# A change to a kernel

A Trainium2 kernel in raw Bass. Each change is traced through the code before it is run; then its result is given, and at the end why.

## The inputs

From the reference program:

~~~python
kernel_name = 'mk_adj_resnorm_d2_adj_r2_0a1044'
~~~

The reference program's inputs, by name, type and shape:

~~~text
x: float32 [128, 128, 128]
adj: float32 [128, 128]
L0_gnn_Wg0: float32 [128, 128]
L0_gnn_bg0: float32 [128]
L0_gnn_Wg1: float32 [128, 128]
L0_gnn_bg1: float32 [128]
L0_gnn_Wih: float32 [4, 512, 128]
L0_gnn_Whh: float32 [4, 512, 128]
L0_gnn_bih: float32 [4, 512]
L0_gnn_bhh: float32 [4, 512]
L1_gnn_W: float32 [3, 128, 128]
L1_gnn_bias: float32 [128]
~~~

## The kernel

This version passes the check below. Lines that stand in the diff are not repeated here, as marked.

~~~python
import concourse.bass as bass
from concourse import mybir
from contextlib import ExitStack
B, T, D = 128, 128, 128
LEVELS = 4
CB = 16
CHUNKS = B // CB
CT = CB * T
STREAMS = 2
SB = CB // STREAMS
BANK = 512
# ... lines 12 to 64 stand in the diff
def adds(stage):
# ... lines 66 to 75 stand in the diff
        self.start = before.end() if before else dict.fromkeys(NAMES, 0)
        self.before = before
        self.through = []
        now = dict(self.start)
        for stage in stages:
            for name, n in adds(stage).items():
# ... lines 82 to 93 stand in the diff
    segs.append(Segment(body(True, True), CHUNKS - 2, 1, segs[-1]))
    segs.append(Segment(body(False, True), 1, CHUNKS - 1, segs[-1]))
    segs.append(Segment(EPILOGUE, 1, CHUNKS, segs[-1]))
    return segs
def build(nc, x, adj_t, w_ih, w_hh, b_ih, b_hh, wg0, bg0, wg1, bg1, w_l1, b_l1, out):
    fp32, fp16 = mybir.dt.float32, mybir.dt.float16
    ALU, ACT = mybir.AluOpType, mybir.ActivationFunctionType
    segments = make_segments()
    ctx = ExitStack()
    with ctx:
        def sb(name, shape, dt=fp32):
            return ctx.enter_context(nc.sbuf_tensor(name, shape, dt))
        def sem(name):
            return ctx.enter_context(nc.semaphore(name))
        adj_sb = sb("adj_sb", [T, T])
        adj3 = sb("adj3", [T, 3, T])
        wg0_sb = sb("wg0_sb", [D, D])
        wg1_sb = sb("wg1_sb", [D, D])
        wl1_sb = sb("wl1_sb", [D, 3, D])
        wih_sb = sb("wih_sb", [D, LEVELS, 4, D])
        whh_sb = sb("whh_sb", [D, LEVELS - 1, 4, D])
        wih_hi = sb("wih_hi", [D, LEVELS - 1, 4, D], fp16)
        wih_lo = sb("wih_lo", [D, LEVELS - 1, 4, D], fp16)
        whh_hi = sb("whh_hi", [D, LEVELS - 1, 4, D], fp16)
        whh_lo = sb("whh_lo", [D, LEVELS - 1, 4, D], fp16)
        bih_sb = sb("bih_sb", [D, LEVELS, 4])
        bhh_sb = sb("bhh_sb", [D, LEVELS, 4])
        gate_bias = sb("gate_bias", [D, LEVELS, 4])
        bg0_rows = sb("bg0_rows", [T, D])
        bg1_rows = sb("bg1_rows", [T, D])
        bl1_rows = sb("bl1_rows", [T, D])
        bias1 = sb("bias1", [D, T])
        neg_bias1 = sb("neg_bias1", [D, T])
        bias2 = sb("bias2", [T, D])
        ident = sb("ident", [D, D], fp16)
        minus_half = sb("minus_half", [T, CB])
        xg = sb("xg", [T, CB, D])
        xr = sb("xr", [T, CB, D])
        z = sb("z", [D, CB, T])
        h1 = sb("h1", [D, CB, T])
        y = sb("y", [T, CB, D])
        h2 = sb("h2", [D, CB, T])
        h_hi = sb("h_hi", [D, CB, T], fp16)
        h_lo = sb("h_lo", [D, CB, T], fp16)
        u = sb("u", [T, CB, D])
        xn = sb("xn", [T, CB, D])
        r = sb("r", [T, CB, D])
        zk = sb("zk", [D, CB, 3, T])
        v = sb("v", [T, CB, D])
        stats = sb("stats", [T, CB, 6])
        mean = sb("mean", [T, CB])
        diff = sb("diff", [T, CB])
        var = sb("var", [T, CB])
        rstd = sb("rstd", [T, CB])
        shift = sb("shift", [T, CB])
        gate = [[sb(f"gate{n}_{g}", [D, BANK]) for g in range(4)] for n in range(2)]
        tanh_c = [sb(f"tanh_c{n}", [D, BANK]) for n in range(2)]
        h_new = [sb(f"h_new{n}", [D, BANK]) for n in range(2)]
# ... lines 152 to 158 stand in the diff
        masks_made = sem("masks_made")
        split_done = sem("split_done")
        bias_ps = sem("bias_ps")
        bias_made = sem("bias_made")
# ... lines 163 to 176 stand in the diff
                    for k, stage in enumerate(seg.stages):
                        run(seg, None, k, stage)
                else:
                    with eng.Fori(0, seg.turns) as n:
                        for k, stage in enumerate(seg.stages):
# ... lines 182 to 187 stand in the diff
            _, p, s, stream, part = stage
            if p == 1:
                b0 = stream * SB + part * (BANK // T)
                return arr[:, b0:b0 + BANK // T, :]
            n = T // p
            part_of = arr[:, stream * SB:(stream + 1) * SB, 0:n * p]
            return part_of.rearrange("h b (w s) -> h b w s", s=p)[:, :, :, s]
        def shaped(ap, stage):
            return ap[:, 0:windows(stage)].rearrange("h (b w) -> h b w", w=T // stage[1])
        block = ctx.enter_context(nc.Block())
        @block.sync
        def _(sp):
            for dst, src in ((adj_sb[:, :], adj_t), (wg0_sb[:, :], wg0), (bg0_rows[:, :], bg0),
                             (wg1_sb[:, :], wg1), (bg1_rows[:, :], bg1)):
                sp.dma_start(dst, src).then_inc(w_loaded, 16)
            def run(seg, n, k, stage):
                chunk = seg.chunk if n is None else n + seg.chunk
                if stage == ("loadx",):
                    ahead = 0 if seg is segments[0] else 1
                    if ahead:
                        sp.wait_ge(S["z_ready"], value(seg, n, "z_ready"))
                    sp.dma_start(xg[:, :, :], x[:, bass.ds((chunk + ahead) * CB, CB), :]
                                 ).then_inc(S["xg_loaded"], 16)
                elif stage == ("loadr",):
# ... lines 212 to 218 stand in the diff
            first = segments[0]
            run(first, None, 0, first.stages[0])
            for dst, src in ((wih_sb[:, :, :, :], w_ih), (bih_sb[:, :, :], b_ih), (bhh_sb[:, :, :], b_hh),
                             (whh_sb[:, :, :, :], w_hh), (wl1_sb[:, :, :], w_l1), (bl1_rows[:, :], b_l1)):
                sp.dma_start(dst, src).then_inc(more_loaded, 16)
            for seg in segments[1:]:
                if seg.turns == 1:
                    for k, stage in enumerate(seg.stages):
                        run(seg, None, k, stage)
                else:
                    with sp.Fori(0, seg.turns) as n:
                        for k, stage in enumerate(seg.stages):
                            run(seg, n, k, stage)
            sp.wait_ge(S["stored"], segments[-1].end()["stored"])
        FIRST_LOADS, MORE_LOADS = 5 * 16, 6 * 16
        @block.gpsimd
        def _(pool):
            nc.gpsimd.memset(ident[:, :], 0.0).then_inc(masks_made, 1)
            nc.gpsimd.memset(minus_half[:, :], -0.5).then_inc(masks_made, 1)
            pool.wait_ge(masks_made, 1)
            nc.gpsimd.affine_select(out=ident[:, :], in_=ident[:, :], compare_op=ALU.not_equal, fill=1.0,
                                    base=0, pattern=[[-1, D]], channel_multiplier=1).then_inc(masks_made, 1)
            pool.wait_ge(w_loaded, FIRST_LOADS)
            for part, (op, sign) in enumerate(((ALU.is_equal, 1), (ALU.is_gt, 1), (ALU.is_gt, -1))):
                nc.gpsimd.affine_select(out=adj3[:, part, :], in_=adj_sb[:, :], compare_op=op, fill=0.0,
                                        base=0, pattern=[[-sign, T]],
# ... lines 245 to 251 stand in the diff
            pool.wait_ge(masks_made, 6)
            walk(pool, run)
        @block.scalar
        def _(act):
            def run(seg, n, k, stage):
# ... lines 257 to 295 stand in the diff
            act.wait_ge(split_done, 6)
            walk(act, run)
# ... lines 298 to 307 stand in the diff
            nc.vector.tensor_tensor(out=gate_bias[:, :, :], in0=bih_sb[:, :, :], in1=bhh_sb[:, :, :],
                                    op=ALU.add).then_inc(split_done, 1)
            pairs = ((wih_sb[:, 1:LEVELS, :, :], wih_hi, wih_lo), (whh_sb[:, :, :, :], whh_hi, whh_lo))
            flat = "k p g n -> k (p g n)"
            for w, hi, lo in pairs:
                nc.vector.tensor_scalar(hi[:, :, :, :].rearrange(flat), w.rearrange(flat), WSCALE, None,
                                        ALU.mult).then_inc(split_done, 1)
            dve.wait_ge(split_done, 3)
            for w, hi, lo in pairs:
                nc.vector.scalar_tensor_tensor(out=lo[:, :, :, :].rearrange(flat), in0=w.rearrange(flat),
                                               scalar=WSCALE, in1=hi[:, :, :, :].rearrange(flat),
                                               op0=ALU.mult, op1=ALU.subtract).then_inc(split_done, 1)
            dve.wait_ge(split_done, 5)
            nc.vector.memset(mean[:, :], 0.0).then_inc(split_done, 1)
            dve.wait_ge(split_done, 6)
            def variances(seg, n, k):
                base = value(seg, n, "dve_order", k) - 5
                count = [0]
                def link(ins, wait=True):
                    count[0] += 1
                    ins.then_inc(S["dve_order"], 1)
                    if wait:
                        dve.wait_ge(S["dve_order"], base + count[0])
                dve.wait_ge(S["stats_ready"], value(seg, n, "stats_ready", k))
                even, odd = stats[:, :, 1], stats[:, :, 4]
                link(nc.vector.tensor_tensor(out=diff[:, :], in0=even, in1=odd, op=ALU.subtract), False)
                link(nc.vector.tensor_tensor(out=mean[:, :], in0=even, in1=odd, op=ALU.add), False)
                link(nc.vector.tensor_tensor(out=var[:, :], in0=stats[:, :, 2], in1=stats[:, :, 5], op=ALU.add))
                link(nc.vector.tensor_tensor(out=diff[:, :], in0=diff[:, :], in1=diff[:, :], op=ALU.mult), False)
                link(nc.vector.tensor_scalar(var[:, :], var[:, :], 1.0 / D, EPS, ALU.mult, ALU.add))
                nc.vector.scalar_tensor_tensor(out=var[:, :], in0=diff[:, :], scalar=0.25, in1=var[:, :],
# ... lines 339 to 364 stand in the diff
                    dve.wait_ge(S[name], value(seg, n, name, k))
                    for b in range(4 * stage[1], 4 * stage[1] + 4):
                        last = nc.vector.bn_stats(stats[:, b, :], src[:, b, :])
# ... lines 368 to 379 stand in the diff
                elif kind == "O":
                    b0 = stage[1] * SB
# ... lines 382 to 396 stand in the diff
                    if kind == "H":
                        pass
                    elif s == 0:
                        nc.vector.tensor_tensor(out=c, in0=g_[GI], in1=g_[GG], op=ALU.mult).then_inc(S["c_ready"], 1)
                    else:
                        nc.vector.tensor_tensor(out=g_[GG], in0=g_[GI], in1=g_[GG],
                                                op=ALU.mult).then_inc(S["dve_order"], 1)
                        dve.wait_ge(S["acts"], acts - 1)
                        nc.vector.tensor_tensor(out=c, in0=g_[GF], in1=c, op=ALU.mult).then_inc(S["dve_order"], 1)
                        dve.wait_ge(S["dve_order"], order)
                        nc.vector.tensor_tensor(out=c, in0=c, in1=g_[GG], op=ALU.add).then_inc(S["c_ready"], 1)
                    if kind == "L":
                        return
                    last_step = s == p - 1
                    if last_step:
                        hi, lo = positions(h_hi, stage), positions(h_lo, stage)
                    else:
                        hi, lo = shaped(prev_hi[stream], stage), shaped(prev_lo[stream], stage)
                    dve.wait_ge(S["acts"], acts)
                    dve.wait_ge(S["tanhc"], value(seg, n, "tanhc", k))
                    nc.vector.tensor_tensor(out=h, in0=g_[GO], in1=tc, op=ALU.mult).then_inc(S["dve_order"], 1)
                    dve.wait_ge(S["dve_order"], order - 1)
                    h = shaped(h_new[unit], stage)
                    nc.vector.tensor_copy(hi, h).then_inc(S["dve_order"], 1)
                    dve.wait_ge(S["dve_order"], order)
                    nc.vector.tensor_tensor(out=lo, in0=h, in1=hi, op=ALU.subtract).then_inc(S["h_done"], 1)
            walk(dve, run)
# ... lines 424 to 522 stand in the diff
                                             stop=True).then_inc(S["gates"], 1)
            pe.wait_ge(masks_made, 6)
            pe.wait_ge(split_done, 6)
            pe.wait_ge(more_loaded, MORE_LOADS)
            walk(pe, run)
def kernel(**inputs):
    import numpy as np
    import concourse.bacc as bacc
    from concourse.bass_utils import run_bass_kernel_spmd
    def f(a):
        return np.asarray(a)
    ih, hh = f(inputs["L0_gnn_Wih"]), f(inputs["L0_gnn_Whh"])
    rows = lambda a: np.broadcast_to(f(a)[None, :], (T, D))
    arrays = {
        "x": f(inputs["x"]).transpose(1, 0, 2),
        "adj_t": f(inputs["adj"]).T,
        "w_ih": ih.reshape(LEVELS, 4, D, D).transpose(3, 0, 1, 2),
        "w_hh": hh.reshape(LEVELS, 4, D, D)[1:].transpose(3, 0, 1, 2),
        "b_ih": f(inputs["L0_gnn_bih"]).reshape(LEVELS, 4, D).transpose(2, 0, 1),
        "b_hh": f(inputs["L0_gnn_bhh"]).reshape(LEVELS, 4, D).transpose(2, 0, 1),
        "wg0": f(inputs["L0_gnn_Wg0"]),
        "bg0": rows(inputs["L0_gnn_bg0"]),
        "wg1": f(inputs["L0_gnn_Wg1"]),
        "bg1": rows(inputs["L0_gnn_bg1"]),
        "w_l1": f(inputs["L1_gnn_W"]).transpose(1, 0, 2),
        "b_l1": rows(inputs["L1_gnn_bias"]),
    }
    nc = bacc.Bacc("TRN2", target_bir_lowering=False, num_devices=1)
    feeds, aps = {}, []
    for name, a in arrays.items():
        feeds[name] = np.ascontiguousarray(a)
        aps.append(nc.dram_tensor(name, a.shape, mybir.dt.float32, kind="ExternalInput").ap())
    out = nc.dram_tensor("out", (T, B, D), mybir.dt.float32, kind="ExternalOutput").ap()
    build(nc, *aps, out)
    got = run_bass_kernel_spmd(nc, [feeds], core_ids=[0]).results[0]["out"]
    return got.transpose(1, 0, 2)
~~~

## The check

Each version is built for the chip and then run in the instruction-level simulator with its race detector on. The run must end, and the outputs must be finite and agree with the reference within bounds. A version can fail by a data race, a semaphore race, a deadlock, NaN or inf, wrong values, a read of memory that it has not written, or a refusal by the build. The simulator fills memory that was never written with NaN and refuses most reads of bytes that still belong to an earlier tile.

## Change 1, to the kernel above

~~~diff
--- before.py
+++ after.py
@@ -12,53 +12,58 @@
 WSCALE = 64.0
 EPS = 1e-5
 GI, GF, GG, GO = range(4)
-def lstm(p, s, stream, part=0, between=()):
-    return [("L", p, s, stream, part), *between, ("H", p, s, stream, part)]
+def lstm(p, s, stream, *between):
+    return [("L", p, s, stream, 0), *between, ("H", p, s, stream, 0)]
 def gate_list(stage):
     return (GG, GI, GO) if stage[2] == 0 else (GG, GI, GF, GO)
 def body(gcn, post):
     def g(*name):
         return [name] if gcn else []
-    def q(*name):
-        return [name] if post else []
-    return (g("loadx")
-            + lstm(1, 0, 0, 0, q("T", 0)) + lstm(1, 0, 0, 1, q("T", 1)) + [("loadr",)]
-            + lstm(1, 0, 1, 0, q("stats1", 0)) + lstm(1, 0, 1, 1, q("stats1", 1))
-            + lstm(2, 0, 0, 0, q("stats1", 2)) + lstm(2, 0, 1, 0, q("stats1", 3) + q("var1"))
-            + lstm(2, 1, 0, 0, q("apply1", 0)) + q("apply1", 1) + lstm(2, 1, 1, 0, q("apply1", 2)) + q("apply1", 3)
-            + q("K", 0) + lstm(3, 0, 0, 0, q("bias", 0)) + q("K", 1) + lstm(3, 0, 1, 0, q("bias", 1)) + q("K", 2)
-            + lstm(3, 1, 0) + lstm(3, 1, 1) + q("K", 3)
-            + lstm(3, 2, 0) + q("O", 0) + lstm(3, 2, 1, 0, q("stats2", 0)) + g("gZ")
-            + lstm(4, 0, 0, 0, q("stats2", 1)) + q("O", 1) + lstm(4, 0, 1, 0, q("stats2", 2)) + g("gH1")
-            + lstm(4, 1, 0, 0, g("evH1", 0)) + g("evH1", 1) + lstm(4, 1, 1, 0, q("stats2", 3) + q("var2")) + g("gY")
-            + lstm(4, 2, 0, 0, g("evY", 0)) + g("evY", 1) + lstm(4, 2, 1, 0, q("apply2", 0)) + q("apply2", 1) + g("gH2")
-            + lstm(4, 3, 0, 0, q("apply2", 2)) + q("apply2", 3) + lstm(4, 3, 1) + q("store"))
-PROLOGUE = [("loadx",), ("gZ",), ("gH1",), ("evH1", 0), ("evH1", 1), ("gY",), ("evY", 0), ("evY", 1), ("gH2",)]
-EPILOGUE = ([("T", 0), ("T", 1)] + [("stats1", j) for j in range(4)] + [("var1",)] + [("apply1", 0), ("K", 0)]
-            + [("apply1", 1), ("K", 1)] + [("bias", 0), ("apply1", 2), ("K", 2)] + [("apply1", 3), ("K", 3)]
-            + [("bias", 1), ("O", 0), ("stats2", 0), ("stats2", 1), ("O", 1), ("stats2", 2), ("stats2", 3)]
-            + [("var2",)] + [("apply2", j) for j in range(4)] + [("store",)])
-ON_PE = ("gZ", "gH1", "gY", "gH2", "T", "K", "O", "L")
+    def q(name, *parts):
+        return [(name, part) for part in parts or (0,)] if post else []
+    level1 = (g("loadx") + [("L", 1, 0, 0, 0)] + q("T", 0) + [("L", 1, 0, 0, 1), ("H", 1, 0, 0, 0)]
+              + q("T", 1) + [("loadr",), ("L", 1, 0, 1, 0), ("H", 1, 0, 0, 1)] + q("stats1", 0)
+              + [("L", 1, 0, 1, 1), ("H", 1, 0, 1, 0)] + q("stats1", 1) + [("H", 1, 0, 1, 1)])
+    level2 = (lstm(2, 0, 0, *q("stats1", 2)) + g("gZ") + lstm(2, 0, 1, *q("stats1", 3)) + q("var1")
+              + lstm(2, 1, 0, *q("shift1"), *q("apply1", 0)) + q("apply1", 1, 2)
+              + lstm(2, 1, 1, *q("apply1", 3)) + q("apply1", 4, 5) + q("K", 0))
+    level3 = (lstm(3, 0, 0, *q("bias", 0), *q("apply1", 6)) + q("apply1", 7) + q("K", 1)
+              + lstm(3, 0, 1, *q("bias", 1)) + q("K", 2) + lstm(3, 1, 0) + g("gH1") + lstm(3, 1, 1) + q("K", 3)
+              + lstm(3, 2, 0) + q("O", 0) + lstm(3, 2, 1, *q("stats2", 0)))
+    level4 = (g("gY") + lstm(4, 0, 0, *q("stats2", 1)) + q("O", 1) + lstm(4, 0, 1, *q("stats2", 2))
+              + lstm(4, 1, 0, *q("stats2", 3)) + q("var2") + lstm(4, 1, 1) + q("shift2") + g("gH2")
+              + lstm(4, 2, 0, *q("apply2", 0)) + q("apply2", 1) + lstm(4, 2, 1, *q("apply2", 2)) + q("apply2", 3)
+              + lstm(4, 3, 0, *q("apply2", 4)) + q("apply2", 5) + lstm(4, 3, 1, *q("apply2", 6))
+              + q("apply2", 7) + q("store"))
+    return level1 + level2 + level3 + level4
+PROLOGUE = [("loadx",), ("gZ",), ("gH1",), ("gY",), ("gH2",)]
+EPILOGUE = ([("T", 0), ("T", 1)] + [("stats1", j) for j in range(4)] + [("var1", 0), ("shift1", 0)]
+            + [("apply1", 0), ("apply1", 1), ("K", 0), ("apply1", 2), ("apply1", 3), ("K", 1)]
+            + [("bias", 0), ("apply1", 4), ("apply1", 5), ("K", 2), ("O", 0), ("apply1", 6), ("apply1", 7), ("K", 3)]
+            + [("bias", 1), ("stats2", 0), ("stats2", 1), ("O", 1), ("stats2", 2), ("stats2", 3)]
+            + [("var2", 0), ("shift2", 0)] + [("apply2", j) for j in range(8)] + [("store", 0)])
+BANKS = {"gZ": 4, "gH1": 4, "gY": 4, "gH2": 4, "T": 2, "K": 4, "O": 2, "L": None}
 ADDS = {
     "loadx": {"xg_loaded": 16},
     "loadr": {"xr_loaded": 16},
-    "gZ": {"for_act": 1, "z_ready": 1},
-    "gH1": {"for_dve": 1},
-    "evH1": {"h1_ready": 1},
-    "gY": {"for_dve": 1},
-    "evY": {"y_ready": 1},
-    "gH2": {"for_act": 1, "h2_ready": 1},
+    "gZ": {"for_act": 1, "z_ready": 2},
+    "gH1": {"for_dve": 1, "h1_ready": 2},
+    "gY": {"for_dve": 1, "y_ready": 2},
+    "gH2": {"for_act": 1, "h2_ready": 2},
     "T": {"for_dve": 1, "u_ready": 1},
-    "K": {"for_act": 1, "zk_ready": 1},
+    "K": {"for_act": 1, "zk_ready": 2},
     "O": {"for_dve": 1, "v_ready": 1},
     "stats1": {"stats_ready": 1},
     "stats2": {"stats_ready": 1},
-    "var1": {"var_ready": 1, "shift_ready": 1, "rstd_ready": 1, "dve_order": 5},
-    "var2": {"var_ready": 1, "shift_ready": 1, "rstd_ready": 1, "dve_order": 5},
+    "var1": {"var_ready": 1, "rstd_ready": 1, "dve_order": 5},
+    "var2": {"var_ready": 1, "rstd_ready": 1, "dve_order": 5},
+    "shift1": {"shift_ready": 1},
+    "shift2": {"shift_ready": 1},
     "apply1": {"xn_ready": 1},
     "apply2": {"out_ready": 1},
     "bias": {"r_ready": 1},
     "store": {"stored": 16},
+    "H": {"tanhc": 1, "h_done": 1, "dve_order": 2},
 }
 READ_BY = {"gZ": "z_ready", "gH1": "h1_ready", "gY": "y_ready", "gH2": "h2_ready", "T": "u_ready",
            "K": "zk_ready", "O": "v_ready", "L": "acts"}
@@ -66,10 +71,8 @@
     if stage[0] == "L":
         n = len(gate_list(stage))
         return {"gates": n, "acts": n, "c_ready": 1, "dve_order": 2 if stage[2] else 0}
-    if stage[0] == "H":
-        return {"tanhc": 1, "h_done": 1, "dve_order": 2}
     return ADDS[stage[0]]
-NAMES = sorted({n for a in ADDS.values() for n in a} | set(adds(("L", 1, 1, 0, 0))) | set(adds(("H", 1, 1, 0, 0))))
+NAMES = sorted({n for a in ADDS.values() for n in a} | set(adds(("L", 1, 1, 0, 0))))
 class Segment:
     def __init__(self, stages, turns, chunk, before):
         self.stages, self.turns, self.chunk = stages, turns, chunk
@@ -82,12 +85,38 @@
                 now[name] += n
             self.through.append(dict(now))
         self.per_turn = {n: now[n] - self.start[n] for n in NAMES}
-        self.slots = [k for k, s in enumerate(stages) if s[0] in ON_PE]
-        assert len(self.slots) % 2 == 0
+        self.banks, self.users = {}, [[] for _ in range(8)]
+        at = 0
+        for k, stage in enumerate(stages):
+            if stage[0] not in BANKS:
+                continue
+            n = BANKS[stage[0]] or len(gate_list(stage))
+            at += BANKS[stage[0]] is not None and at % 2
+            self.banks[k] = [(at + j) % 8 for j in range(n)]
+            for j, bank in enumerate(self.banks[k]):
+                self.users[bank].append((k, j))
+            at += n
     def end(self):
         return {n: self.start[n] + self.turns * self.per_turn[n] for n in NAMES}
-    def half(self, k):
-        return self.slots.index(k) % 2
+    def read(self, k, j):
+        kind = self.stages[k][0]
+        name, of, n = READ_BY[kind], adds(self.stages[k]), len(self.banks[k])
+        return name, self.through[k][name] - of[name] + 1 + (j if kind == "L" else j // 2)
+    def last_reads(self, bank):
+        if not self.users[bank]:
+            return {}
+        name, at = self.read(*self.users[bank][-1])
+        return {name: self.start[name] + self.per_turn[name] - at}
+    def free(self, k, j):
+        bank = self.banks[k][j]
+        turn = self.users[bank].index((k, j))
+        if turn:
+            return [self.read(*self.users[bank][turn - 1])]
+        waits = {}
+        for seg in ([self.before] if self.before else []) + ([self] if self.turns > 1 else []):
+            for name, short in seg.last_reads(bank).items():
+                waits[name] = min(short, waits.get(name, short))
+        return [(name, self.start[name] - short) for name, short in sorted(waits.items())]
 def make_segments():
     segs = [Segment(PROLOGUE, 1, 0, None)]
     segs.append(Segment(body(True, False), 1, 0, segs[-1]))
@@ -152,7 +181,7 @@
         cell = [sb(f"cell{a}", [D, BANK]) for a in range(STREAMS)]
         prev_hi = [sb(f"prev_hi{a}", [D, BANK], fp16) for a in range(STREAMS)]
         prev_lo = [sb(f"prev_lo{a}", [D, BANK], fp16) for a in range(STREAMS)]
-        ps = ctx.enter_context(nc.psum_tensor("ps", [128, 2, 4, BANK], fp32))
+        ps = ctx.enter_context(nc.psum_tensor("ps", [128, 8, BANK], fp32))
         S = {name: sem(name) for name in NAMES}
         w_loaded = sem("w_loaded")
         more_loaded = sem("more_loaded")
@@ -163,14 +192,9 @@
         def value(seg, n, name, k=None):
             at = seg.start[name] if k is None else seg.through[k][name]
             return at if n is None else n * seg.per_turn[name] + at
-        def find(seg, k, *stage):
-            at = seg.stages.index(stage)
-            assert at < k
-            return at
-        def read_through(seg, k):
-            kind = seg.stages[k][0]
-            last = {"gH1": ("evH1", 1), "gY": ("evY", 1)}.get(kind)
-            return READ_BY[kind], seg.stages.index(last) if last else k
+        def pair(seg, k, half=0):
+            bank = seg.banks[k][2 * half]
+            return ps[:, bank:bank + 2, :].rearrange("d q (b t) -> d (q b) t", t=T)
         def walk(eng, run):
             for seg in segments:
                 if seg.turns == 1:
@@ -182,6 +206,8 @@
                             run(seg, n, k, stage)
         def lstm_index(seg, k):
             return sum(s[0] == seg.stages[k][0] for s in seg.stages[:k])
+        def unit_done(seg, n, k, back):
+            return value(seg, n, "h_done") + lstm_index(seg, k) + 1 - back
         def windows(stage):
             return SB * (T // stage[1]) if stage[1] > 1 else BANK
         def positions(arr, stage):
@@ -212,7 +238,7 @@
                     if seg.chunk:
                         sp.wait_ge(S["u_ready"], value(seg, n, "u_ready", k))
                     sp.dma_start(xr[:, :, :], x[:, bass.ds(chunk * CB, CB), :]).then_inc(S["xr_loaded"], 16)
-                elif stage == ("store",):
+                elif stage[0] == "store":
                     sp.wait_ge(S["out_ready"], value(seg, n, "out_ready", k))
                     sp.dma_start(out[:, bass.ds((chunk - 1) * CB, CB), :], v[:, :, :]
                                  ).then_inc(S["stored"], 16)
@@ -245,7 +271,7 @@
                                         channel_multiplier=sign).then_inc(masks_made, 1)
             pool.wait_ge(more_loaded, MORE_LOADS)
             def run(seg, n, k, stage):
-                if stage in (("var1",), ("var2",)):
+                if stage[0] in ("var1", "var2"):
                     pool.wait_ge(S["var_ready"], value(seg, n, "var_ready", k))
                     nc.gpsimd.tensor_tensor(out=rstd[:, :], in0=var[:, :], in1=minus_half[:, :],
                                             op=ALU.pow).then_inc(S["rstd_ready"], 1)
@@ -257,39 +283,39 @@
                 kind = stage[0]
                 if kind in ("gZ", "gH2", "K"):
                     act.wait_ge(S["for_act"], value(seg, n, "for_act", k))
-                    half = seg.half(k)
-                if kind == "gZ":
-                    nc.scalar.activation(z[:, :, :], ps[:, half, :, :].rearrange("d q (b t) -> d (q b) t", t=T),
-                                         ACT.Copy).then_inc(S["z_ready"], 1)
-                elif kind == "gH2":
-                    nc.scalar.activation(h2[:, :, :], ps[:, half, :, :].rearrange("d q (b t) -> d (q b) t", t=T),
-                                         ACT.Relu).then_inc(S["h2_ready"], 1)
-                elif kind == "K":
-                    b0 = 4 * stage[1]
-                    nc.scalar.activation(zk[:, b0:b0 + 4, :, :].rearrange("d b k t -> d b (k t)"),
-                                         ps[:, half, :, 0:3 * T], ACT.Copy).then_inc(S["zk_ready"], 1)
+                    for half in range(2):
+                        if kind == "gZ":
+                            nc.scalar.activation(z[:, half * SB:(half + 1) * SB, :], pair(seg, k, half),
+                                                 ACT.Copy).then_inc(S["z_ready"], 1)
+                        elif kind == "gH2":
+                            nc.scalar.activation(h2[:, half * SB:(half + 1) * SB, :], pair(seg, k, half),
+                                                 ACT.Relu).then_inc(S["h2_ready"], 1)
+                        else:
+                            b0, bank = 4 * stage[1] + 2 * half, seg.banks[k][2 * half]
+                            nc.scalar.activation(zk[:, b0:b0 + 2, :, :].rearrange("d b k t -> d b (k t)"),
+                                                 ps[:, bank:bank + 2, 0:3 * T], ACT.Copy).then_inc(S["zk_ready"], 1)
                 elif kind == "L":
                     _, p, s, stream, part = stage
-                    unit, half, w = lstm_index(seg, k) % 2, seg.half(k), windows(stage)
+                    unit, w = lstm_index(seg, k) % 2, windows(stage)
                     gates = gate_list(stage)
                     if not (seg.start["h_done"] == 0 and lstm_index(seg, k) < 2):
-                        act.wait_ge(S["h_done"], value(seg, n, "h_done", k) - 1)
+                        act.wait_ge(S["h_done"], unit_done(seg, n, k, 2))
                     ready = value(seg, n, "gates", k)
                     for j, g in enumerate(gates):
                         act.wait_ge(S["gates"], ready - len(gates) + 1 + j)
-                        nc.scalar.activation(gate[unit][g][:, 0:w], ps[:, half, g, 0:w],
+                        nc.scalar.activation(gate[unit][g][:, 0:w], ps[:, seg.banks[k][j], 0:w],
                                              ACT.Tanh if g == GG else ACT.Sigmoid,
                                              bias=gate_bias[:, p - 1, g:g + 1],
                                              scale=1.0 if p == 1 else 1.0 / WSCALE).then_inc(S["acts"], 1)
                 elif kind == "H":
                     unit, w = lstm_index(seg, k) % 2, windows(stage)
                     act.wait_ge(S["c_ready"], value(seg, n, "c_ready", k))
-                    nc.scalar.activation(tanh_c[unit][:, 0:w], cell[stage[3]][:, 0:w],
+                    nc.scalar.activation(tanh_c[unit][:, 0:w], cell[unit][:, 0:w],
                                          ACT.Tanh).then_inc(S["tanhc"], 1)
                 elif kind in ("apply1", "apply2"):
                     src, dst, name = (u, xn, "xn_ready") if kind == "apply1" else (v, v, "out_ready")
                     act.wait_ge(S["shift_ready"], value(seg, n, "shift_ready", k))
-                    for b in range(4 * stage[1], 4 * stage[1] + 4):
+                    for b in (2 * stage[1], 2 * stage[1] + 1):
                         last = nc.scalar.activation(dst[:, b, :], src[:, b, :], ACT.Identity,
                                                     bias=shift[:, b:b + 1], scale=rstd[:, b:b + 1])
                     last.then_inc(S[name], 1)
@@ -298,10 +324,10 @@
         @block.vector
         def _(dve):
             dve.wait_ge(bias_ps, 1)
-            nc.vector.tensor_copy(bias1[:, :], ps[:, 0, 0, 0:T]).then_inc(bias_made, 1)
-            nc.vector.tensor_scalar(neg_bias1[:, :], ps[:, 0, 0, 0:T], -1.0, None, ALU.mult).then_inc(bias_made, 1)
+            nc.vector.tensor_copy(bias1[:, :], ps[:, 0, 0:T]).then_inc(bias_made, 1)
+            nc.vector.tensor_scalar(neg_bias1[:, :], ps[:, 0, 0:T], -1.0, None, ALU.mult).then_inc(bias_made, 1)
             dve.wait_ge(bias_ps, 2)
-            nc.vector.tensor_tensor(out=bias2[:, :], in0=ps[:, 1, 0, 0:D], in1=bg1_rows[:, :],
+            nc.vector.tensor_tensor(out=bias2[:, :], in0=ps[:, 1, 0:D], in1=bg1_rows[:, :],
                                     op=ALU.add).then_inc(bias_made, 1)
             dve.wait_ge(bias_made, 3)
             dve.wait_ge(more_loaded, MORE_LOADS)
@@ -339,26 +365,22 @@
                                                op0=ALU.mult, op1=ALU.add).then_inc(S["var_ready"], 1)
             def run(seg, n, k, stage):
                 kind = stage[0]
-                if kind in ("evH1", "evY"):
-                    made = find(seg, k, "gH1" if kind == "evH1" else "gY")
-                elif kind in ("T", "O"):
-                    made = k
-                if kind in ("evH1", "evY", "T", "O"):
-                    dve.wait_ge(S["for_dve"], value(seg, n, "for_dve", made))
-                    whole = ps[:, seg.half(made), :, :].rearrange("d q (b t) -> d (q b) t", t=T)
-                    b0 = stage[1] * SB
-                if kind == "evH1":
-                    nc.vector.tensor_tensor(out=h1[:, b0:b0 + SB, :], in0=whole[:, b0:b0 + SB, :],
-                                            in1=neg_bias1[:, :].unsqueeze(1).broadcast_to([D, SB, T]),
-                                            op=ALU.max).then_inc(S["h1_ready"], 1)
-                elif kind == "evY":
-                    nc.vector.tensor_tensor(out=y[:, b0:b0 + SB, :], in0=whole[:, b0:b0 + SB, :],
-                                            in1=bias2[:, :].unsqueeze(1).broadcast_to([T, SB, D]),
-                                            op=ALU.add).then_inc(S["y_ready"], 1)
+                if kind in ("gH1", "gY", "T", "O"):
+                    dve.wait_ge(S["for_dve"], value(seg, n, "for_dve", k))
+                if kind == "gH1":
+                    for half in range(2):
+                        nc.vector.tensor_tensor(out=h1[:, half * SB:(half + 1) * SB, :], in0=pair(seg, k, half),
+                                                in1=neg_bias1[:, :].unsqueeze(1).broadcast_to([D, SB, T]),
+                                                op=ALU.max).then_inc(S["h1_ready"], 1)
+                elif kind == "gY":
+                    for half in range(2):
+                        nc.vector.tensor_tensor(out=y[:, half * SB:(half + 1) * SB, :], in0=pair(seg, k, half),
+                                                in1=bias2[:, :].unsqueeze(1).broadcast_to([T, SB, D]),
+                                                op=ALU.add).then_inc(S["y_ready"], 1)
                 elif kind == "T":
                     b0 = stage[1] * SB
                     dve.wait_ge(S["xr_loaded"], value(seg, n, "xr_loaded"))
-                    nc.vector.tensor_tensor(out=u[:, b0:b0 + SB, :], in0=whole[:, 0:SB, :],
+                    nc.vector.tensor_tensor(out=u[:, b0:b0 + SB, :], in0=pair(seg, k),
                                             in1=xr[:, b0:b0 + SB, :], op=ALU.add).then_inc(S["u_ready"], 1)
                 elif kind in ("stats1", "stats2"):
                     src, name = (u, "u_ready") if kind == "stats1" else (v, "v_ready")
@@ -368,12 +390,13 @@
                     last.then_inc(S["stats_ready"], 1)
                 elif kind in ("var1", "var2"):
                     variances(seg, n, k)
+                elif kind in ("shift1", "shift2"):
                     dve.wait_ge(S["rstd_ready"], value(seg, n, "rstd_ready", k))
                     nc.vector.scalar_tensor_tensor(out=shift[:, :], in0=mean[:, :], scalar=-0.5, in1=rstd[:, :],
                                                    op0=ALU.mult, op1=ALU.mult).then_inc(S["shift_ready"], 1)
                 elif kind == "bias":
                     b0 = stage[1] * SB
-                    dve.wait_ge(S["xn_ready"], value(seg, n, "xn_ready") + 2 * stage[1] + 2)
+                    dve.wait_ge(S["xn_ready"], value(seg, n, "xn_ready") + 4 * stage[1] + 4)
                     nc.vector.tensor_tensor(out=r[:, b0:b0 + SB, :], in0=xn[:, b0:b0 + SB, :],
                                             in1=bl1_rows[:, :].unsqueeze(1).broadcast_to([T, SB, D]),
                                             op=ALU.add).then_inc(S["r_ready"], 1)
@@ -382,15 +405,15 @@
                     dve.wait_ge(S["r_ready"], value(seg, n, "r_ready", k))
                     if seg.start["out_ready"] or n is not None:
                         dve.wait_ge(S["stored"], value(seg, n, "stored"))
-                    nc.vector.tensor_tensor(out=v[:, b0:b0 + SB, :], in0=whole[:, 0:SB, :],
+                    nc.vector.tensor_tensor(out=v[:, b0:b0 + SB, :], in0=pair(seg, k),
                                             in1=r[:, b0:b0 + SB, :], op=ALU.add).then_inc(S["v_ready"], 1)
                 elif kind in ("L", "H"):
                     _, p, s, stream, part = stage
                     unit, w = lstm_index(seg, k) % 2, windows(stage)
                     gates = gate_list(stage)
                     g_ = [t[:, 0:w] for t in gate[unit]]
-                    c, tc, h = cell[stream][:, 0:w], tanh_c[unit][:, 0:w], h_new[unit][:, 0:w]
-                    acts = value(seg, n, "acts", k)
+                    c, tc, h = cell[unit][:, 0:w], tanh_c[unit][:, 0:w], h_new[unit][:, 0:w]
+                    acts = value(seg, n, "acts", seg.stages.index(("L",) + stage[1:]))
                     order = value(seg, n, "dve_order", k)
                     if kind == "L":
                         dve.wait_ge(S["acts"], acts - len(gates) + 2)
@@ -424,99 +447,106 @@
         @block.tensor
         def _(pe):
             pe.wait_ge(w_loaded, FIRST_LOADS)
-            nc.tensor.matmul(ps[:, 0, 0, 0:T], bg0_rows[:, :], adj_sb[:, :], start=True, stop=True).then_inc(bias_ps, 1)
+            nc.tensor.matmul(ps[:, 0, 0:T], bg0_rows[:, :], adj_sb[:, :], start=True, stop=True).then_inc(bias_ps, 1)
             pe.wait_ge(bias_made, 2)
-            nc.tensor.matmul(ps[:, 1, 0, 0:D], bias1[:, :], wg1_sb[:, :], start=True, stop=True).then_inc(bias_ps, 1)
+            nc.tensor.matmul(ps[:, 1, 0:D], bias1[:, :], wg1_sb[:, :], start=True, stop=True).then_inc(bias_ps, 1)
             pe.wait_ge(bias_made, 3)
-            def free_half(seg, n, k):
-                slot = seg.slots.index(k)
-                if slot >= 2:
-                    at = seg.slots[slot - 2]
-                    name, at = read_through(seg, at)
-                    pe.wait_ge(S[name], value(seg, n, name, at))
-                elif seg.before:
-                    prior = seg.before
-                    name = READ_BY[prior.stages[prior.slots[slot - 2]][0]]
-                    back = value(seg, n, name)
-                    later = sum(adds(prior.stages[at]).get(name, 0) for at in prior.slots[slot - 2:][1:])
-                    pe.wait_ge(S[name], back - later)
+            def free(seg, n, k, j, count=1):
+                waits = {}
+                for jj in range(j, j + count):
+                    for name, at in seg.free(k, jj):
+                        waits[name] = max(at, waits.get(name, at))
+                for name, at in waits.items():
+                    pe.wait_ge(S[name], at if n is None else n * seg.per_turn[name] + at)
             def run(seg, n, k, stage):
                 kind = stage[0]
-                if kind not in ON_PE:
+                if kind not in BANKS:
                     return
-                half = seg.half(k)
-                free_half(seg, n, k)
-                whole = ps[:, half, :, :].rearrange("d q (b t) -> d (q b) t", t=T)
                 if kind == "gZ":
                     pe.wait_ge(S["xg_loaded"], value(seg, n, "xg_loaded", k))
-                    for b in range(CB):
-                        last = nc.tensor.matmul(whole[:, b, :], xg[:, b, :], adj_sb[:, :], start=True, stop=True)
+                    for half in range(2):
+                        free(seg, n, k, 2 * half, 2)
+                        for j in range(SB):
+                            last = nc.tensor.matmul(pair(seg, k, half)[:, j, :], xg[:, half * SB + j, :],
+                                                    adj_sb[:, :], start=True, stop=True)
                     last.then_inc(S["for_act"], 1)
                 elif kind == "gH1":
-                    pe.wait_ge(S["z_ready"], value(seg, n, "z_ready", k))
-                    for q in range(4):
-                        last = nc.tensor.matmul(ps[:, half, q, :], wg0_sb[:, :], z[:, 4 * q:4 * q + 4, :],
-                                                start=True, stop=True)
+                    for half in range(2):
+                        free(seg, n, k, 2 * half, 2)
+                        pe.wait_ge(S["z_ready"], value(seg, n, "z_ready", k) - 1 + half)
+                        for q in (2 * half, 2 * half + 1):
+                            last = nc.tensor.matmul(ps[:, seg.banks[k][q], :], wg0_sb[:, :], z[:, 4 * q:4 * q + 4, :],
+                                                    start=True, stop=True)
                     last.then_inc(S["for_dve"], 1)
                 elif kind == "gY":
-                    pe.wait_ge(S["h1_ready"], value(seg, n, "h1_ready", k))
-                    for b in range(CB):
-                        last = nc.tensor.matmul(whole[:, b, :], h1[:, b, :], wg1_sb[:, :], start=True, stop=True)
+                    for half in range(2):
+                        free(seg, n, k, 2 * half, 2)
+                        pe.wait_ge(S["h1_ready"], value(seg, n, "h1_ready", k) - 1 + half)
+                        for j in range(SB):
+                            last = nc.tensor.matmul(pair(seg, k, half)[:, j, :], h1[:, half * SB + j, :],
+                                                    wg1_sb[:, :], start=True, stop=True)
                     last.then_inc(S["for_dve"], 1)
                 elif kind == "gH2":
-                    pe.wait_ge(S["y_ready"], value(seg, n, "y_ready", k))
-                    for b in range(CB):
-                        last = nc.tensor.matmul(whole[:, b, :], y[:, b, :], adj_sb[:, :], start=True, stop=True)
+                    for half in range(2):
+                        free(seg, n, k, 2 * half, 2)
+                        pe.wait_ge(S["y_ready"], value(seg, n, "y_ready", k) - 1 + half)
+                        for j in range(SB):
+                            last = nc.tensor.matmul(pair(seg, k, half)[:, j, :], y[:, half * SB + j, :],
+                                                    adj_sb[:, :], start=True, stop=True)
                     last.then_inc(S["for_act"], 1)
                 elif kind == "T":
+                    free(seg, n, k, 0, 2)
                     pe.wait_ge(S["h_done"], value(seg, n, "h_done") - (1 if stage[1] == 0 else 0))
                     for j in range(SB):
                         b = stage[1] * SB + j
-                        nc.tensor.matmul(whole[:, j, :], h_hi[:, b, :], ident[:, :], start=True, stop=False)
-                        last = nc.tensor.matmul(whole[:, j, :], h_lo[:, b, :], ident[:, :], start=False, stop=True)
+                        nc.tensor.matmul(pair(seg, k)[:, j, :], h_hi[:, b, :], ident[:, :], start=True, stop=False)
+                        last = nc.tensor.matmul(pair(seg, k)[:, j, :], h_lo[:, b, :], ident[:, :],
+                                                start=False, stop=True)
                     last.then_inc(S["for_dve"], 1)
                 elif kind == "K":
-                    pe.wait_ge(S["xn_ready"], value(seg, n, "xn_ready") + stage[1] + 1)
+                    pe.wait_ge(S["xn_ready"], value(seg, n, "xn_ready") + 2 * stage[1] + 2)
                     for j in range(4):
-                        last = nc.tensor.matmul(ps[:, half, j, 0:3 * T], xn[:, 4 * stage[1] + j, :],
+                        free(seg, n, k, j)
+                        last = nc.tensor.matmul(ps[:, seg.banks[k][j], 0:3 * T], xn[:, 4 * stage[1] + j, :],
                                                 adj3[:, :, :].rearrange("s k t -> s (k t)"), start=True, stop=True)
                     last.then_inc(S["for_act"], 1)
                 elif kind == "O":
+                    free(seg, n, k, 0, 2)
                     b0 = stage[1] * SB
-                    pe.wait_ge(S["zk_ready"], value(seg, n, "zk_ready") + 2 * stage[1] + 2)
+                    pe.wait_ge(S["zk_ready"], value(seg, n, "zk_ready") + 4 * stage[1] + 4)
                     for j in range(SB):
                         for part in range(3):
-                            last = nc.tensor.matmul(whole[:, j, :], zk[:, b0 + j, part, :], wl1_sb[:, part, :],
+                            last = nc.tensor.matmul(pair(seg, k)[:, j, :], zk[:, b0 + j, part, :], wl1_sb[:, part, :],
                                                     start=part == 0, stop=part == 2)
                     last.then_inc(S["for_dve"], 1)
                 elif kind == "L":
                     _, p, s, stream, part = stage
                     gates = gate_list(stage)
                     if p == 1:
-                        pe.wait_ge(S["h2_ready"], value(seg, n, "h2_ready"))
-                        for g in gates:
-                            nc.tensor.matmul(ps[:, half, g, :], wih_sb[:, 0, g, :], positions(h2, stage),
+                        pe.wait_ge(S["h2_ready"], value(seg, n, "h2_ready") - 1 + stream)
+                        for j, g in enumerate(gates):
+                            free(seg, n, k, j)
+                            nc.tensor.matmul(ps[:, seg.banks[k][j], :], wih_sb[:, 0, g, :], positions(h2, stage),
                                              start=True, stop=True).then_inc(S["gates"], 1)
                         return
                     if s == 0:
-                        before = [j for j in range(k) if seg.stages[j][0] == "H" and seg.stages[j][3] == stream][-1]
-                        pe.wait_ge(S["h_done"], value(seg, n, "h_done", before))
+                        pe.wait_ge(S["h_done"], unit_done(seg, n, k, 3 if p == 2 and stream == 0 else 2))
                     x_hi, x_lo = positions(h_hi, stage), positions(h_lo, stage)
                     w_hi, w_lo = wih_hi[:, p - 2, :, :], wih_lo[:, p - 2, :, :]
-                    for g in gates:
-                        o = shaped(ps[:, half, g, :], stage)
+                    for j, g in enumerate(gates):
+                        free(seg, n, k, j)
+                        o = shaped(ps[:, seg.banks[k][j], :], stage)
                         nc.tensor.matmul(o, w_hi[:, g, :], x_hi, start=True, stop=False)
                         nc.tensor.matmul(o, w_hi[:, g, :], x_lo, start=False, stop=False)
                         last = nc.tensor.matmul(o, w_lo[:, g, :], x_hi, start=False, stop=s == 0)
                         if s == 0:
                             last.then_inc(S["gates"], 1)
                     if s > 0:
-                        before = find(seg, k, "H", p, s - 1, stream, 0)
-                        pe.wait_ge(S["h_done"], value(seg, n, "h_done", before))
+                        pe.wait_ge(S["h_done"], unit_done(seg, n, k, 2))
                         x_hi, x_lo = shaped(prev_hi[stream], stage), shaped(prev_lo[stream], stage)
                         w_hi, w_lo = whh_hi[:, p - 2, :, :], whh_lo[:, p - 2, :, :]
-                        for g in gates:
-                            o = shaped(ps[:, half, g, :], stage)
+                        for j, g in enumerate(gates):
+                            o = shaped(ps[:, seg.banks[k][j], :], stage)
                             nc.tensor.matmul(o, w_hi[:, g, :], x_hi, start=False, stop=False)
                             nc.tensor.matmul(o, w_hi[:, g, :], x_lo, start=False, stop=False)
                             nc.tensor.matmul(o, w_lo[:, g, :], x_hi, start=False,
~~~

### Trace

**Step 1. The diff, in order.**
- `lstm`, `body`: stages reordered; level 1 interleaves L and H. `shift1`/`shift2` split from `var`; `apply` goes from 4 parts to 8. PROLOGUE and EPILOGUE follow.
- `BANKS`, `ADDS`: 4 or 2 banks per fixed-size stage; `z/h1/y/h2/zk_ready` add 2; `H` moves into `ADDS`.
- `Segment`: `banks`, `users`, `read`, `last_reads`, `free` replace halves.
- `ps` becomes [128, 8, 512]; helpers `pair` and `unit_done`.
- SP: `store` test. Pool: `var` test.
- ACT: two half evacuations; gates from `seg.banks[k][j]`; `cell[unit]`; two batches per apply.
- DVE: `gH1`, `gY`, T, O through `pair`; `shift` stage; new `acts` index.
- PE: `free` per bank, new wait values.

**Step 2. Bank allocation.** Does a pair ever wrap past bank 7? Fixed-size stages round `at` up to even, so `banks[k][2*half]` is even and `bank:bank+2` stays inside 8. For the final body (no gcn), L takes 0..2, T 4..5, L 6..8, T 10..11. Continuing, K0 ends at 36, O0 at 70, L(4,3,0) takes 99..102 and L(4,3,1) takes 103..106, which are banks 7, 0, 1, 2. Each gate's accumulation has its own bank. T and O close each 128-column group before the next `start=True` in that bank, so cleared bits do no harm.

**Step 3. Are banks freed by the right count?** `read` gives the j-th `acts`, or `j // 2` of a two-part reader. PROLOGUE gY half 0 uses banks 0,1 and waits `z_ready` 1, the ACT read of those two. Across segments, `min(short)` picks the latest read for a name, and different names are all waited for. In the loop the value is `n*per_turn + start - short`: at n=0 it covers the segment before, at n=1 and the last turn the previous turn. No target exceeds the end of the previous turn, so no cycle arises here. The setup uses of banks 0,1 close with `pe.wait_ge(bias_made, 3)`.

**Step 4. LSTM units.** There are 4+4+6+8 = 22 L stages per body, so parity carries over. Indices 0..3 use units 0,1,0,1; from index 4 on the unit equals the stream, so `cell[unit]` carries the right state. ACT at index 2 waits `h_done` start+1, meaning H0, which precedes it. Index 3 waits start+2, H1. L(2,0,0), index 4, uses back 3: start+2, both H of stream 0. L(2,0,1) waits start+4. L(3,0,0), index 8, waits start+7, H(2,1,0). L(4,0,0), index 14, waits start+13, H(3,2,0). For s>0, back 2 is the same stream's preceding step. H takes `acts` from its own L, so GO is present. H0 overwrites h[0:4] only after DVE's T0 waited `for_dve`; H2 follows T1 likewise.

**Step 5. Graph stages.** `gH1` waits `z_ready` start+1 then +2; `gY` and `gH2` do the same with h1 and y. Level 1 waits `h2_ready` start-1 for stream 0 and start for stream 1, matching halves. PE's later `for_act` or `for_dve` orders overwrites of z, h1, y, h2. `loadx` waits for the full `z_ready` before replacing xg. Vector instructions have one PSUM tensor input each; ACT's K copy has shapes [128,2,384] on both sides.

**Step 6. Post stages.** K0 needs apply1 0,1: start+2. K3 waits start+8. `bias` waits +4 and +8; O waits `zk_ready` +4 and +8. EPILOGUE places K1 after apply1 3 and O0 after K1 and bias 0. `stats2` 2,3 follow O1. These counts agree.

**Step 7. Who still reads `rstd` and `shift` when they are rewritten?** For var2, DVE has passed O1, whose matmuls waited for all eight apply1 parts through K, so that overwrite is ordered. For var1 of a next body, DVE first runs L(1,0,0,0) and waits for `acts` that ACT produces after apply2 7. ScalarE's queue is strict FIFO, so that closes in the loop and at the entry of body(False, True).

**Step 8. And var1 of EPILOGUE, which has no L?** The last body now ends on ACT as L(4,3,1), apply2 6, H(4,3,1), apply2 7. Apply2 7 reads `shift[:, b:b+1]` and `rstd[:, b:b+1]` for b = 14 and 15. Eight bodies give `tanhc` 176, `h_done` 176 and `acts` 8*78 = 624; `out_ready` reaches 56 with apply2 7.

DVE's last wait on ACT in that body is `tanhc` 176, posted by H(4,3,1) before apply2 7. The old order had apply2 3 before lstm(4,3,1), so that tanh covered all reads.

EPILOGUE T0 takes banks 0,1: PE waits `acts` 623 and `h_done` 175. T1 takes banks 2,3: `acts` 624 and `h_done` 176. All precede apply2 7. DVE then waits `for_dve` and the earlier `xr_loaded`, runs stats1 0..3 on `u_ready`, and runs `variances` on `stats_ready` and `dve_order`. None needs apply2 7.

**Step 9. Can Pool supply the missing order?** Pool waits only `S["var_ready"]`, 15 here, then writes `out=rstd[:, :]`, all 16 columns. `var_ready` 15 comes from the DVE chain of step 8. Therefore the Pool write of `rstd` columns 14,15 and ACT's apply2 7 read have no path between them. DVE next waits `rstd_ready` 15 and writes `out=shift[:, :]`, again unordered with the same ACT instructions.

Does another wait close it? SP waits `out_ready` 56 for the store, but DVE waits `stored` only at O0, after shift1. Both segments have `turns == 1`, so `walk` takes the straight branch with no loop edge between them. The overview in the Trainium skill says engines run in parallel and synchronize only through semaphores; elapsed time orders nothing.

**Step 10. Remaining places.** The v overwrite at O waits `stored`; xn's overwrite in EPILOGUE follows `shift_ready` 15, after DVE's last bias; xr is reloaded only after `u_ready`. `mean` and `var` are not read by ACT.

**Step 11. Weighing.** Bank reuse, LSTM counts and part counts close. The fault is at the join of the last body and EPILOGUE: `rstd`, then `shift`, are overwritten while apply2 7 may still read them. The path is missing on every schedule; the values would probably survive by timing. The forecast is a reported data race on `rstd`.

Verdict before the run: it fails with a data race (chance of passing: 7 in 100).

### Result

The version failed with a data race.

~~~text
RaceCondition: Single-core race (core 0)
WRITE(rstd) without proper synchronization with prior op READ(rstd) which is Activation instruction #1111, but this WRITE is only synchronized with Activation instructions through #1110.
Prior Instruction I-1196 : ACT Activation wait:S[shift_ready]>=14 out=[dt.float32@v_set+1792:[[2048, 128], [1, 128]]] in=[dt.float32@v_set+1792:[[2048, 128], [1, 128]], dt.float32@shift_set+14:[[16, 128], [1, 1]], dt.float32@rstd_set+14:[[16, 128], [1, 1]], 0] func=ActivationFunctionType.Identity 
Current Instruction I-155 :  PL TensorTensor wait:S[var_ready]>=15 out=[dt.float32@rstd_set:[[16, 128], [1, 16]]] in=[dt.float32@var_set:[[16, 128], [1, 16]], dt.float32@minus_half_set:[[16, 128], [1, 16]]] op=AluOpType.pow  update:S[rstd_ready]++1
~~~

## Trying a fix

Steps 8 and 9 already found this fault. Pool instruction I-155, waiting only for var_ready>=15, is EPILOGUE's var1 write of rstd. ACT #1111 (I-1196) reads rstd_set+14 in the last body's apply2 7, and the write is synchronized only through #1110.

~~~diff
--- before.py
+++ after.py
@@ -273,4 +273,6 @@
             def run(seg, n, k, stage):
                 if stage[0] in ("var1", "var2"):
+                    if stage[0] == "var1":
+                        pool.wait_ge(S["out_ready"], value(seg, n, "out_ready", k))
                     pool.wait_ge(S["var_ready"], value(seg, n, "var_ready", k))
                     nc.gpsimd.tensor_tensor(out=rstd[:, :], in0=var[:, :], in1=minus_half[:, :],
~~~

At EPILOGUE's var1 the new wait is out_ready 56, posted by apply2 7, so the rstd write follows every old read. DVE's shift write follows through rstd_ready 15. In the loop the target is 8n, reached in earlier turns, and apply2 7 needs only shift_ready 14, so no cycle arises. Later out_ready increments come from the same ACT queue. var2 stays ordered through O1. A second fault hidden in EPILOGUE is the remaining risk. Chance of passing: 90 in 100.

The patched version passed the check.

The run confirms that ordering Pool's write behind `apply2` 7 removes the race; it was not run on a chip. The patch cures the fault: `rstd` waits directly, `shift` through `rstd_ready` 15. In the post bodies the wait repeats existing order; in EPILOGUE it supplies the order that was missing. "needs only shift_ready 14" holds for its own wait; ACT order also puts `H(4,3,1)` and its `c_ready` wait first.

## Why change 1 failed

The deciding rule, from the Trainium skill's overview, is that engines order only through semaphores. A buffer that another engine reads may be rewritten only after a wait, direct or through other engines, that its last read precedes. Before the change the wait for the last unit's `tanhc` served for both buffers, because every ACT read of them stood ahead of that tanh. A chip has the same missing order; whether timing would expose it is not run.

The trace in hindsight. The forecast was right, and steps 8 and 9 decided it. Recounted: 78 `acts` and 22 LSTM units per body, giving 624 and 176; seven post bodies give `out_ready` 56. One sentence of step 8 is too strong: "All precede apply2 7" holds for the `acts` values, but DVE posts `h_done` 176 after `tanhc` 176, with no order against `apply2` 7; it only does not need that read. The conclusion of the step stands. The second race in step 9, DVE's `shift` write, was never reported by itself; in the patched version that write follows Pool's new wait through `rstd_ready`. The patched version keeps the bank and count code untouched, and its pass supports the closings in steps 2 to 6 as far as the simulator goes.

To carry over. When a stage is moved past the last instruction whose semaphore the next segment waits on, trace its reads into the following segment, especially an epilogue without the stages that supplied the order inside the loop.
